# A change to a kernel

A Trainium2 kernel in Tile for eight cores. Each change is traced through the code before it is run; then its result is given, and at the end why.

## The inputs

From the reference program:

~~~python
kernel_name = 'mk_decoder_postln_d1_seqx_r8_d47cce'
~~~

The reference program's inputs, by name, type and shape, before any split over the cores:

~~~text
x: bfloat16 [16, 128, 256]
ctx_512: bfloat16 [16, 128, 64]
L0_xattn_Wq: bfloat16 [256, 256]
L0_xattn_Wkv_expand: bfloat16 [512, 64]
L0_xattn_Wout: bfloat16 [256, 256]
L0_ffn_gate_w: bfloat16 [256, 32]
L0_ffn_w_gate: bfloat16 [32, 256, 96]
L0_ffn_w_up: bfloat16 [32, 256, 96]
L0_ffn_w_down: bfloat16 [32, 96, 256]
~~~

## The kernel

This version passes the check below. Lines that stand in the diff are not repeated here, as marked.

~~~python
import ml_dtypes
import numpy as np
import concourse.bass as bass
from concourse import mybir
BF = mybir.dt.bfloat16
F32 = mybir.dt.float32
ALU = mybir.AluOpType
ACTF = mybir.ActivationFunctionType
AX = mybir.AxisListType
PSUM = bass.MemoryType.PSUM
EPS = 1e-5
def input_shard_spec():
    return {
        "x": (("core_a", "core_b", "hbm"), None, None),
        "ctx_512": (("core_a", "core_b", "hbm"), None, None),
    }
# ... lines 17 to 276 stand in the diff
                        pq[:, oc, :],
                        wqT[:, ic, oc * 128 : oc * 128 + 128],
                        x1T[:, ic, :],
# ... lines 280 to 303 stand in the diff
                        s3[:, h, :], kb[b][:, oc, h0 + h, :], qT[:, oc, :], start=False, stop=False
# ... lines 305 to 460 stand in the diff
~~~

## The check

Each version is built for the chip and then run in the instruction-level simulator with its race detector on. The run must end, and the outputs must be finite and agree with the reference within bounds. A version can fail by a data race, a semaphore race, a deadlock, NaN or inf, wrong values, a read of memory that it has not written, or a refusal by the build. The simulator fills memory that was never written with NaN and refuses most reads of bytes that still belong to an earlier tile. Tile gives a tile its slot at its first write; tiles of one tag take their slots in the order in which the code first writes them, while other ready work may be reordered; a deadlock over slots is found when the kernel is built.

## Change 1, to the kernel above

~~~diff
--- before.py
+++ after.py
@@ -17,260 +17,272 @@
 def _token_of_partition():
     p = np.arange(128)
     return (p // 64) * 64 + 2 * (p % 32) + (p // 32) % 2
+def _pack(parts):
+    off, cols, n = {}, [], 0
+    for k, v in parts.items():
+        off[k] = (n, v.shape[1])
+        n += v.shape[1]
+        cols.append(v)
+    return np.concatenate(cols, 1).astype(ml_dtypes.bfloat16), off
 def _constants():
     tok = _token_of_partition()
     p = np.arange(128)
-    parts = {}
-    parts["ident"] = np.eye(128)
-    parts["causal"] = np.where(p[None, :] > tok[:, None], -1e30, 0.0)
-    tri = np.zeros((128, 129))
-    tri[:, :128] = tok[:, None] < tok[None, :]
-    tri[:, 128] = 1.0
-    parts["tri"] = tri
-    sel = np.zeros((128, 16, 128))
-    for h in range(16):
-        sel[h, h] = 1.0
-    parts["sel"] = sel.reshape(128, -1)
-    eb = np.zeros((128, 8, 4, 32))
-    for e in range(32):
-        eb[e, e // 4, e % 4] = 1.0
-    parts["eb"] = eb.reshape(128, -1)
     hm = (p[:, None] // 16 == np.arange(8)[None, :]).astype(float)
     xbm = np.zeros((128, 2, 4, 32))
     for par in range(2):
         for m in range(4):
             xbm[:, par, m, :] = hm[:, 2 * m + par][:, None]
-    parts["xbm"] = xbm.reshape(128, -1)
     vbm = np.zeros((128, 2, 2, 4, 2, 16))
     for par in range(2):
         for m in range(4):
             vbm[32 * m : 32 * m + 32, par, :, m, par, :] = 1.0
-    parts["vbm"] = vbm.reshape(128, -1)
-    parts["vone"] = (p[:, None] // 32 == np.arange(4)[None, :]).astype(float)
-    off, cols = {}, []
-    n = 0
-    for k, v in parts.items():
-        off[k] = (n, v.shape[1])
-        n += v.shape[1]
-        cols.append(v)
-    return np.concatenate(cols, 1).astype(ml_dtypes.bfloat16), off, hm.astype(np.float32)
+    tri = np.zeros((128, 129))
+    tri[:, :128] = tok[:, None] < tok[None, :]
+    tri[:, 128] = 1.0
+    first = {"ident": np.eye(128), "xbm": xbm.reshape(128, -1)}
+    second = {
+        "vbm": vbm.reshape(128, -1),
+        "vone": (p[:, None] // 32 == np.arange(4)[None, :]).astype(float),
+        "causal": np.where(p[None, :] > tok[:, None], -1e30, 0.0),
+        "tri": tri,
+    }
+    sel = np.zeros((32, 16, 128))
+    for h in range(16):
+        sel[h, h] = 1.0
+    eb = np.zeros((32, 8, 4, 32))
+    for e in range(32):
+        eb[e, e // 4, e % 4] = 1.0
+    third = {"sel": sel.reshape(32, -1), "eb": eb.reshape(32, -1)}
+    return [_pack(q) for q in (first, second, third)], hm.astype(np.float32)
 def kernel(tc, ins, outs):
     nc = tc.nc
     out = outs[0]
     x, ctx = ins["x"], ins["ctx_512"]
     wq, wkv, wo = ins["L0_xattn_Wq"], ins["L0_xattn_Wkv_expand"], ins["L0_xattn_Wout"]
     gw, wgate, wup, wdown = (ins["L0_ffn_" + k] for k in ("gate_w", "w_gate", "w_up", "w_down"))
-    cnp, coff, hm_np = _constants()
-    cdram = nc.inline_tensor(cnp, name="cpack")
+    ENG = mybir.EngineType
+    packs, hm_np = _constants()
+    cdram = [nc.inline_tensor(p, name=f"cpack{i}") for i, (p, _) in enumerate(packs)]
     hdram = nc.inline_tensor(hm_np, name="hpack")
     pref = np.zeros((8, 2, 16), np.float32)
     for r in range(8):
         for b in range(2):
             pref[r, b, : 2 * r + b] = 1.0
     pdram = nc.inline_tensor(pref.reshape(8, 32), name="ppack")
-    pid = nc.sync.partition_id()
     with (
         tc.sbuf_pool(name="const", bufs=1) as cp,
-        tc.sbuf_pool(name="work", bufs=2) as wp,
-        tc.psum_pool(name="ps", bufs=8) as pp,
+        tc.psum_pool(name="ps", bufs=1) as pp,
     ):
-        def ps(shape, dtype=F32, name="ps"):
-            return pp.tile(shape, dtype, tag="bank", name=name)
-        xb = [cp.tile([128, 256], BF, name=f"xb{b}") for b in range(2)]
-        xv = [cp.tile([128, 4, 256], BF, name=f"xv{b}") for b in range(2)]
-        for b in range(2):
+        uid = [0]
+        def bank(k, shape, dtype=F32):
+            uid[0] += 1
+            return pp.tile(shape, dtype, name=f"ps{uid[0]}", offset=2048 * k)
+        def sb(shape, dtype, name):
+            return cp.tile(shape, dtype, name=name)
+        xb = [sb([128, 256], BF, f"xb{b}") for b in range(2)]
+        cpk = [sb(list(p.shape), BF, f"cpk{i}") for i, (p, _) in enumerate(packs)]
+        def load_x(b):
             for s in range(2):
                 v = x[b, s * 64 : s * 64 + 64, :].rearrange("(i par) c -> par i c", par=2)
-                for par in range(2):
-                    g = 2 * s + par
-                    nc.sync.dma_start(out=xb[b][g * 32 : g * 32 + 32, :], in_=v[par])
-        cpk = cp.tile([128, cnp.shape[1]], BF, name="cpk")
-        nc.scalar.dma_start(out=cpk[:], in_=cdram[:, :])
-        hm = cp.tile([128, 8], F32, name="hm")
-        nc.scalar.dma_start(out=hm[:], in_=hdram[:, :])
-        ctxs = cp.tile([128, 2, 64], BF, name="ctxs")
+                nc.sync.dma_start(out=xb[b][s * 64 : s * 64 + 64, :], in_=v)
+        load_x(0)
+        nc.scalar.dma_start(out=cpk[0][:], in_=cdram[0][:, :])
+        load_x(1)
+        ctxs = sb([128, 2, 64], BF, "ctxs")
         nc.scalar.dma_start(out=ctxs[:], in_=ctx[:, :, :].rearrange("b s c -> s b c"))
-        wkvn = cp.tile([128, 4, 2, 64], BF, name="wkvn")
-        for d in range(2):
-            nc.scalar.dma_start(out=wkvn[:, :, d, :], in_=wkv[:, :].rearrange("(a p) c -> p a c", p=128))
-        for b in range(2):
+        xv = [sb([128, 4, 256], BF, f"xv{b}") for b in range(2)]
+        def load_xv(b):
             v = x[b].rearrange("(s j par) c -> j s (par c)", s=2, par=2)
             for m in range(4):
                 nc.sync.dma_start(
                     out=xv[b][m * 32 : m * 32 + 32, :, :].rearrange("j (s p) c -> j s (p c)", s=2), in_=v
                 )
-        wqn = cp.tile([128, 2, 256], BF, name="wqn")
-        nc.scalar.dma_start(out=wqn[:], in_=wq[:, :].rearrange("(a p) c -> p a c", p=128))
-        won = cp.tile([128, 2, 256], BF, name="won")
-        nc.scalar.dma_start(out=won[:], in_=wo[:, :].rearrange("(a p) c -> p a c", p=128))
-        gws = cp.tile([128, 2, 32], BF, name="gws")
-        nc.scalar.dma_start(out=gws[:], in_=gw[:, :].rearrange("(p c) e -> p c e", c=2))
-        prf = cp.tile([32, 2, 16], F32, name="prf")
-        nc.sync.dma_start(
+        wkvn = sb([128, 4, 64], BF, "wkvn")
+        nc.scalar.dma_start(out=wkvn[:], in_=wkv[:, :].rearrange("(a p) c -> p a c", p=128))
+        load_xv(0)
+        nc.sync.dma_start(out=cpk[1][:], in_=cdram[1][:, :])
+        wqn = sb([128, 2, 256], BF, "wqn")
+        nc.sync.dma_start(out=wqn[:], in_=wq[:, :].rearrange("(a p) c -> p a c", p=128))
+        load_xv(1)
+        nc.sync.dma_start(out=cpk[2][:], in_=cdram[2][:, :])
+        hm = sb([128, 8], F32, "hm")
+        nc.gpsimd.dma_start(out=hm[:], in_=hdram[:, :])
+        won = sb([128, 2, 256], BF, "won")
+        nc.sync.dma_start(out=won[:], in_=wo[:, :].rearrange("(a p) c -> p a c", p=128))
+        gws = sb([128, 2, 32], BF, "gws")
+        nc.sync.dma_start(out=gws[:], in_=gw[:, :].rearrange("(p c) e -> p c e", c=2))
+        pid = nc.gpsimd.partition_id()
+        prf = sb([32, 2, 16], F32, "prf")
+        nc.gpsimd.dma_start(
             out=prf[:].rearrange("e b t -> e (b t)"),
             in_=pdram[bass.ds(pid, 1), :].to_broadcast([32, 32]),
         )
-        wgs = cp.tile([128, 2, 3072], BF, name="wgs")
-        wus = cp.tile([128, 2, 3072], BF, name="wus")
-        wds = cp.tile([128, 8, 3, 256], BF, name="wds")
-        for q in range(4):
-            e0 = q * 8
+        wgs = sb([128, 2, 3072], BF, "wgs")
+        wus = sb([128, 2, 3072], BF, "wus")
+        wds = sb([128, 8, 3, 256], BF, "wds")
+        for q in range(2):
+            e0 = q * 16
             for ws, wd in ((wgs, wgate), (wus, wup)):
                 for c in range(2):
                     nc.sync.dma_start(
-                        out=ws[:, c, e0 * 96 : e0 * 96 + 768].rearrange("p (e i) -> p e i", i=96),
-                        in_=wd[e0 : e0 + 8].rearrange("e (p c) i -> c p e i", c=2)[c],
+                        out=ws[:, c, e0 * 96 : e0 * 96 + 1536].rearrange("p (e i) -> p e i", i=96),
+                        in_=wd[e0 : e0 + 16].rearrange("e (p c) i -> c p e i", c=2)[c],
                     )
         nc.sync.dma_start(
             out=wds[:].rearrange("p t k h -> p t (k h)"),
             in_=wdown[:, :, :].rearrange("e i h -> (e i h)").rearrange("(t p f) -> p t f", t=8, p=128),
         )
-        def C(name, p=128):
-            o, w = coff[name]
-            return cpk[:p, o : o + w]
-        ident = C("ident")
-        causal = C("causal")
+        def C(i, name, p=128):
+            o, w = packs[i][1][name]
+            return cpk[i][:p, o : o + w]
+        ident = C(0, "ident")
+        causal = C(1, "causal")
         identb = ident.unsqueeze(1).to_broadcast([128, 4, 128])
         causalb = causal.unsqueeze(1).to_broadcast([128, 4, 128])
-        mhalf = cp.tile([128, 1], F32, name="mhalf")
+        xbm = C(0, "xbm").rearrange("p (r m i) -> p r m i", r=2, m=4)
+        vbm = C(1, "vbm").rearrange("p (r c f) -> p r c f", r=2, c=2)
+        sel = C(2, "sel", 16).rearrange("p (h k) -> p h k", h=16)
+        eb = C(2, "eb", 32).rearrange("e (t f) -> e t f", t=8)
+        mhalf = sb([128, 1], F32, "mhalf")
         nc.gpsimd.memset(mhalf[:], -0.5)
-        p0 = ps([128, 128], BF)
-        nc.tensor.transpose(p0[:], ctxs[:].rearrange("s b c -> s (b c)"), ident)
-        ctxT = cp.tile([128, 128], BF, name="ctxT")
-        nc.vector.tensor_copy(ctxT[:], p0[:])
-        p1 = ps([128, 4, 128], BF)
-        for a in range(4):
-            nc.tensor.transpose(p1[:, a, :], wkvn[:, a].rearrange("p d c -> p (d c)"), ident)
-        wkvT = cp.tile([128, 512], BF, name="wkvT")
-        nc.vector.tensor_copy(wkvT[:], p1[:].rearrange("p a f -> p (a f)"))
-        def transposed_weight(wn, name):
-            wt = cp.tile([128, 2, 256], BF, name=name)
-            for ic in range(2):
-                pt = ps([128, 256], BF)
-                for oc in range(2):
-                    nc.tensor.transpose(
-                        pt[:, oc * 128 : oc * 128 + 128], wn[:, oc, ic * 128 : ic * 128 + 128], ident
-                    )
-                nc.scalar.copy(wt[:, ic, :], pt[:])
-            return wt
-        kb, vaug = [], []
-        for b in range(2):
-            r = slice(b * 64, b * 64 + 64)
-            kt = wp.tile([128, 2, 128], BF, name="kt")
-            pk = ps([128, 2, 128])
-            for oc in range(2):
-                nc.tensor.matmul(
-                    pk[:, oc, :], wkvT[r, oc * 128 : oc * 128 + 128], ctxT[r, :], start=True, stop=True
-                )
-            nc.scalar.copy(kt[:], pk[:])
-            kbt = cp.tile([128, 2, 8, 128], BF, name=f"kb{b}")
-            for h in range(8):
-                nc.gpsimd.tensor_scalar(kbt[:, :, h, :], kt[:], hm[:, h : h + 1], None, ALU.mult)
-            kb.append(kbt)
-            pv = ps([128, 256])
-            nc.tensor.matmul(pv[:], ctxT[r, :], wkvT[r, 256:512], start=True, stop=True)
-            va = cp.tile([128, 16, 17], BF, name=f"va{b}")
-            nc.gpsimd.memset(va[:, :, 16:17], 1.0)
-            nc.scalar.copy(va[:, :, 0:16], pv[:].rearrange("p (h c) -> p h c", h=16))
-            vaug.append(va)
-        wqT = transposed_weight(wqn, "wqT")
-        woT = transposed_weight(won, "woT")
-        vbm = C("vbm").rearrange("p (r f) -> p r f", r=2)
-        vb = []
-        for b in range(2):
-            t = cp.tile([128, 4, 2, 132], BF, name=f"vb{b}")
-            for g in range(4):
-                for c in range(2):
-                    nc.gpsimd.tensor_tensor(
-                        t[:, g, c, 0:128],
-                        xv[b][:, g, c * 128 : c * 128 + 128],
-                        vbm[:, g % 2, c * 128 : c * 128 + 128],
-                        ALU.mult,
-                    )
-                    nc.gpsimd.tensor_copy(t[:, g, c, 128:132], C("vone"))
-            vb.append(t)
         def layernorm(z, o, tag):
-            st = wp.tile([128, 6], F32, name="st" + tag)
+            st = sb([128, 6], F32, "st" + tag)
             nc.vector.bn_stats(st[:], z)
-            ag = wp.tile([128, 2], F32, name="ag" + tag)
+            ag = sb([128, 2], F32, "ag" + tag)
             nc.vector.bn_aggr(ag[:], st[:])
-            ve = wp.tile([128, 1], F32, name="ve" + tag)
-            nc.gpsimd.tensor_scalar(ve[:], ag[:, 1:2], EPS, None, ALU.add)
-            rs = wp.tile([128, 1], F32, name="rs" + tag)
+            ve = sb([128, 1], F32, "ve" + tag)
+            nc.vector.tensor_scalar(ve[:], ag[:, 1:2], EPS, None, ALU.add)
+            rs = sb([128, 1], F32, "rs" + tag)
             nc.gpsimd.tensor_tensor(rs[:], ve[:], mhalf[:], ALU.pow)
             nc.vector.tensor_scalar(o, z, ag[:, 0:1], rs[:], ALU.subtract, ALU.mult)
-        x2T = cp.tile([128, 2, 256], BF, name="x2T")
-        x2n, wt_sb, msel, pos = [], [], [], []
-        cnt = cp.tile([32, 2], F32, name="cnt")
-        for b in range(2):
-            pxt = ps([128, 2, 128], BF)
+        x1n = [None, None]
+        def self_attention(b):
+            k0 = 3 * b
+            pxt = bank(k0, [128, 2, 128], BF)
             for c in range(2):
                 nc.tensor.transpose(pxt[:, c, :], xb[b][:, c * 128 : c * 128 + 128], ident)
-            xT = wp.tile([128, 2, 128], BF, name="xT")
+            xT = sb([128, 2, 128], BF, f"xT{b}")
             nc.scalar.copy(xT[:], pxt[:])
-            xB = wp.tile([128, 2, 4, 4, 32], BF, name="xB")
-            xbm = C("xbm").rearrange("p (r m i) -> p r m i", r=2, m=4)
-            for c in range(2):
-                for g in range(4):
-                    nc.vector.tensor_tensor(
-                        xB[:, c, g],
-                        xT[:, c, g * 32 : g * 32 + 32].unsqueeze(1).to_broadcast([128, 4, 32]),
-                        xbm[:, g % 2],
-                        ALU.mult,
-                    )
-            s1 = ps([128, 8, 32])
+            xB = sb([128, 2, 2, 2, 4, 32], BF, f"xB{b}")
+            xTv = xT[:].rearrange("p c (s r i) -> p (c s) r i", s=2, r=2)
+            xBv = xB[:].rearrange("p c s r m i -> p (c s) r m i")
+            for par in range(2):
+                nc.vector.tensor_tensor(
+                    xBv[:, :, par],
+                    xTv[:, :, par, :].unsqueeze(2).to_broadcast([128, 4, 4, 32]),
+                    xbm[:, par].unsqueeze(1).to_broadcast([128, 4, 4, 32]),
+                    ALU.mult,
+                )
+            s1 = bank(k0 + 1, [128, 8, 32])
             for c in range(2):
                 for g in range(4):
                     nc.tensor.matmul(
                         s1[g * 32 : g * 32 + 32, c * 4 : c * 4 + 4, :].rearrange("p m j -> p (m j)"),
                         xT[:, c, g * 32 : g * 32 + 32],
-                        xB[:, c, g].rearrange("p m i -> p (m i)"),
+                        xB[:, c, g // 2, g % 2].rearrange("p m i -> p (m i)"),
                         start=True,
                         stop=True,
                     )
-            m1 = wp.tile([128, 8], F32, name="m1")
+            m1 = sb([128, 8], F32, f"m1{b}")
             nc.vector.tensor_reduce(m1[:], s1[:], AX.X, ALU.max)
-            s1s = wp.tile([128, 8, 32], F32, name="s1s")
+            s1s = sb([128, 8, 32], F32, f"s1s{b}")
             nc.vector.tensor_tensor(
                 s1s[:], s1[:], m1[:].unsqueeze(2).to_broadcast([128, 8, 32]), ALU.subtract
             )
-            p1t = wp.tile([128, 256], BF, name="p1t")
+            p1t = sb([128, 256], BF, f"p1t{b}")
             nc.scalar.activation(p1t[:], s1s[:].rearrange("p m j -> p (m j)"), ACTF.Exp, scale=0.25)
-            ppt = ps([128, 2, 128], BF)
+            vb = sb([128, 4, 2, 132], BF, f"vb{b}")
+            for par in range(2):
+                nc.vector.tensor_tensor(
+                    vb[:, par::2, :, 0:128],
+                    xv[b][:, par::2, :].rearrange("p s (c f) -> p s c f", c=2),
+                    vbm[:, par].unsqueeze(1).to_broadcast([128, 2, 2, 128]),
+                    ALU.mult,
+                )
+            nc.vector.tensor_copy(
+                vb[:, :, :, 128:132].rearrange("p g c f -> p (g c) f"),
+                C(1, "vone").unsqueeze(1).to_broadcast([128, 8, 4]),
+            )
+            ppt = bank(k0 + 2, [128, 2, 128], BF)
             for c in range(2):
                 nc.tensor.transpose(ppt[:, c, :], p1t[:, c * 128 : c * 128 + 128], ident)
-            pT = wp.tile([128, 2, 128], BF, name="pT")
+            pT = sb([128, 2, 128], BF, f"pT{b}")
             nc.scalar.copy(pT[:], ppt[:])
-            o1 = ps([128, 2, 132])
+            o1 = bank(k0, [128, 2, 132])
             for c in range(2):
                 for g in range(4):
                     nc.tensor.matmul(
                         o1[g * 32 : g * 32 + 32, c, :],
                         pT[:, c, g * 32 : g * 32 + 32],
-                        vb[b][:, g, c, :],
+                        vb[:, g, c, :],
                         start=True,
                         stop=True,
                     )
-            r1 = wp.tile([128, 2, 4], F32, name="r1")
+            r1 = sb([128, 2, 4], F32, f"r1{b}")
             nc.vector.reciprocal(r1[:], o1[:, :, 128:132])
-            a1 = wp.tile([128, 2, 4, 32], F32, name="a1")
-            for c in range(2):
-                nc.vector.tensor_tensor(
-                    a1[:, c],
-                    o1[:, c, 0:128].rearrange("p (m f) -> p m f", m=4),
-                    r1[:, c].unsqueeze(2).to_broadcast([128, 4, 32]),
-                    ALU.mult,
-                )
-            z1 = wp.tile([128, 256], F32, name="z1")
+            a1 = sb([128, 2, 4, 32], F32, f"a1{b}")
+            nc.vector.tensor_tensor(
+                a1[:],
+                o1[:, :, 0:128].rearrange("p c (m f) -> p c m f", m=4),
+                r1[:].unsqueeze(3).to_broadcast([128, 2, 4, 32]),
+                ALU.mult,
+            )
+            z1 = sb([128, 256], F32, f"z1{b}")
             nc.vector.tensor_tensor(z1[:], a1[:].rearrange("p c m f -> p (c m f)"), xb[b][:], ALU.add)
-            x1n = wp.tile([128, 256], BF, name="x1n")
-            layernorm(z1[:], x1n[:], "1")
-            px1 = ps([128, 2, 128], BF)
-            for c in range(2):
-                nc.tensor.transpose(px1[:, c, :], x1n[:, c * 128 : c * 128 + 128], ident)
-            x1T = wp.tile([128, 2, 128], BF, name="x1T")
+            x1n[b] = sb([128, 256], BF, f"x1n{b}")
+            layernorm(z1[:], x1n[b][:], f"1{b}")
+        kb = [sb([128, 2, 8, 128], BF, f"kb{b}") for b in range(2)]
+        vaug = [sb([128, 16, 17], BF, f"va{b}") for b in range(2)]
+        for b in range(2):
+            nc.gpsimd.memset(vaug[b][:, :, 16:17], 1.0)
+        wqT = sb([128, 2, 256], BF, "wqT")
+        woT = sb([128, 2, 256], BF, "woT")
+        kvT = {}
+        def transposed_weight(wn, wt, k):
+            pt = bank(k, [128, 2, 256], BF)
+            for ic in range(2):
+                for oc in range(2):
+                    nc.tensor.transpose(
+                        pt[:, ic, oc * 128 : oc * 128 + 128], wn[:, oc, ic * 128 : ic * 128 + 128], ident
+                    )
+            nc.scalar.copy(wt[:], pt[:])
+        def prep_kv_weights():
+            p0 = bank(6, [64, 2, 128], BF)
+            for b in range(2):
+                nc.tensor.transpose(p0[:, b, :], ctxs[:, b, :], ident)
+            ctxT = sb([64, 2, 128], BF, "ctxT")
+            nc.scalar.copy(ctxT[:], p0[:])
+            p1 = bank(7, [64, 4, 128], BF)
+            for a in range(4):
+                nc.tensor.transpose(p1[:, a, :], wkvn[:, a], ident)
+            wkvT = sb([64, 512], BF, "wkvT")
+            nc.scalar.copy(wkvT[:], p1[:].rearrange("p a f -> p (a f)"))
+            kvT["c"], kvT["w"] = ctxT, wkvT
+        def prep_kv(b):
+            ctxT, wkvT = kvT["c"], kvT["w"]
+            pk = bank(6, [128, 2, 128])
+            for oc in range(2):
+                nc.tensor.matmul(
+                    pk[:, oc, :], wkvT[:, oc * 128 : oc * 128 + 128], ctxT[:, b, :], start=True, stop=True
+                )
+            kt = sb([128, 2, 128], BF, f"kt{b}")
+            nc.scalar.copy(kt[:], pk[:])
+            for h in range(8):
+                nc.vector.tensor_scalar(kb[b][:, :, h, :], kt[:], hm[:, h : h + 1], None, ALU.mult)
+            pv = bank(7, [128, 256])
+            nc.tensor.matmul(pv[:], ctxT[:, b, :], wkvT[:, 256:512], start=True, stop=True)
+            nc.scalar.copy(vaug[b][:, :, 0:16], pv[:].rearrange("p (h c) -> p h c", h=16))
+        x2n = [None, None]
+        x2T = [sb([128, 2, 128], BF, f"x2T{b}") for b in range(2)]
+        last_exp = []
+        def cross_attention(b):
+            k0 = 3 * b
+            px1 = bank(k0 + 1, [128, 2, 128], BF)
+            for c in range(2):
+                nc.tensor.transpose(px1[:, c, :], x1n[b][:, c * 128 : c * 128 + 128], ident)
+            x1T = sb([128, 2, 128], BF, f"x1T{b}")
             nc.scalar.copy(x1T[:], px1[:])
-            pq = ps([128, 2, 128])
+            pq = bank(k0 + 2, [128, 2, 128])
             for oc in range(2):
                 for ic in range(2):
                     nc.tensor.matmul(
@@ -280,24 +292,23 @@
                         start=ic == 0,
                         stop=ic == 1,
                     )
-            qT = wp.tile([128, 2, 128], BF, name="qT")
+            qT = sb([128, 2, 128], BF, f"qT{b}")
             nc.scalar.copy(qT[:], pq[:])
-            negm = wp.tile([128, 16], BF, name="negm")
+            negm = sb([128, 16], BF, f"negm{b}")
             for hg in range(4):
                 oc, h0 = hg // 2, (hg % 2) * 4
-                s2 = ps([128, 4, 128])
+                s2 = bank(k0 + hg % 3, [128, 4, 128])
                 nc.tensor.matmul(s2[:], ident, causalb, start=True, stop=False)
                 nc.tensor.matmul(s2[:], qT[:, oc, :], kb[b][:, oc, h0 : h0 + 4, :], start=False, stop=True)
                 nc.vector.tensor_reduce(negm[:, hg * 4 : hg * 4 + 4], s2[:], AX.X, ALU.max, negate=True)
-            pm = ps([16, 128], BF)
+            pm = bank(k0 + 1, [16, 128], BF)
             nc.tensor.transpose(pm[:], negm[:], ident)
-            nmT = wp.tile([16, 128], BF, name="nmT")
+            nmT = sb([16, 128], BF, f"nmT{b}")
             nc.vector.tensor_copy(nmT[:], pm[:])
-            sel = C("sel", 16).rearrange("p (h k) -> p h k", h=16)
-            o2 = ps([128, 16, 17], name="o2")
+            o2 = bank(k0 + 1, [128, 16, 17])
             for hg in range(4):
                 oc, h0 = hg // 2, (hg % 2) * 4
-                s3 = ps([128, 4, 128])
+                s3 = bank(k0 + 2 * ((hg + 1) % 2), [128, 4, 128])
                 nc.tensor.matmul(s3[:], causal, identb, start=True, stop=False)
                 for h in range(4):
                     nc.tensor.matmul(
@@ -305,156 +316,197 @@
                     )
                 for h in range(4):
                     nc.tensor.matmul(s3[:, h, :], sel[:, hg * 4 + h, :], nmT[:], start=False, stop=h == 3)
-                et = wp.tile([128, 4, 128], BF, name="et", bufs=4)
-                nc.scalar.activation(et[:], s3[:], ACTF.Exp, scale=0.25)
+                et = sb([128, 4, 128], BF, f"et{b}{hg}")
+                i = nc.scalar.activation(et[:], s3[:], ACTF.Exp, scale=0.25)
+                last_exp.append(i)
                 for h in range(4):
                     nc.tensor.matmul(
                         o2[:, hg * 4 + h, :], et[:, h, :], vaug[b][:, hg * 4 + h, :], start=True, stop=True
                     )
-            r2 = wp.tile([128, 16], F32, name="r2")
+            r2 = sb([128, 16], F32, f"r2{b}")
             nc.vector.reciprocal(r2[:], o2[:, :, 16])
-            a2 = wp.tile([128, 16, 16], BF, name="a2")
+            a2 = sb([128, 16, 16], BF, f"a2{b}")
             nc.vector.tensor_tensor(
                 a2[:], o2[:, :, 0:16], r2[:].unsqueeze(2).to_broadcast([128, 16, 16]), ALU.mult
             )
-            pa = ps([128, 2, 128], BF)
+            pa = bank(k0 + 2, [128, 2, 128], BF)
             a2f = a2[:].rearrange("p h c -> p (h c)")
             for c in range(2):
                 nc.tensor.transpose(pa[:, c, :], a2f[:, c * 128 : c * 128 + 128], ident)
-            aT = wp.tile([128, 2, 128], BF, name="aT")
+            aT = sb([128, 2, 128], BF, f"aT{b}")
             nc.scalar.copy(aT[:], pa[:])
-            po = ps([128, 256])
+            po = bank(k0, [128, 256])
             for c in range(2):
                 nc.tensor.matmul(po[:], aT[:, c, :], woT[:, c, :], start=c == 0, stop=c == 1)
-            z2 = wp.tile([128, 256], F32, name="z2")
-            nc.vector.tensor_tensor(z2[:], po[:], x1n[:], ALU.add)
-            x2 = cp.tile([128, 256], BF, name=f"x2_{b}")
-            layernorm(z2[:], x2[:].rearrange("t (p c) -> t p c", c=2).rearrange("t p c -> t (p c)"), "2")
-            x2n.append(x2)
-            px2 = ps([128, 2, 128], BF)
+            z2 = sb([128, 256], F32, f"z2{b}")
+            nc.vector.tensor_tensor(z2[:], po[:], x1n[b][:], ALU.add)
+            x2 = sb([128, 256], BF, f"x2_{b}")
+            layernorm(z2[:], x2[:], f"2{b}")
+            x2n[b] = x2
+            px2 = bank(k0 + 1, [128, 2, 128], BF)
             for c in range(2):
                 nc.tensor.transpose(px2[:, c, :], x2[:].rearrange("t (p c) -> t c p", c=2)[:, c, :], ident)
-            nc.scalar.copy(x2T[:, :, b * 128 : b * 128 + 128], px2[:])
-            pl = ps([128, 32])
-            for c in range(2):
-                nc.tensor.matmul(
-                    pl[:], x2T[:, c, b * 128 : b * 128 + 128], gws[:, c, :], start=c == 0, stop=c == 1
-                )
-            lg = wp.tile([128, 32], F32, name="lg")
+            nc.scalar.copy(x2T[b][:], px2[:])
+        cnt = sb([32, 2], F32, "cnt")
+        wt_sb, pos = [None, None], [None, None]
+        def router(b):
+            k0 = 3 * b
+            pl = bank(k0 + 2, [128, 32])
+            for c in range(2):
+                nc.tensor.matmul(pl[:], x2T[b][:, c, :], gws[:, c, :], start=c == 0, stop=c == 1)
+            lg = sb([128, 32], F32, f"lg{b}")
             nc.vector.tensor_copy(lg[:], pl[:])
-            mx = wp.tile([128, 8], F32, name="mx")
+            mx = sb([128, 8], F32, f"mx{b}")
             nc.vector.max(mx[:], lg[:])
-            rep = wp.tile([128, 32], F32, name="rep")
+            rep = sb([128, 32], F32, f"rep{b}")
             nc.vector.match_replace(rep[:], mx[:], lg[:], -3e38)
-            ms = wp.tile([128, 32], BF, name="ms")
+            ms = sb([128, 32], BF, f"ms{b}")
             nc.vector.tensor_tensor(ms[:], rep[:], lg[:], ALU.not_equal)
-            lm = wp.tile([128, 32], F32, name="lm")
+            pps = bank(k0 + 2, [32, 129])
+            nc.tensor.matmul(pps[:], ms[:], C(1, "tri"), start=True, stop=True)
+            nc.vector.tensor_copy(cnt[:, b : b + 1], pps[:, 128:129])
+            pos[b] = sb([32, 128], F32, f"pos{b}")
+            nc.vector.tensor_copy(pos[b][:], pps[:, 0:128])
+            lm = sb([128, 32], F32, f"lm{b}")
             nc.vector.tensor_scalar(lm[:], lg[:], mx[:, 0:1], None, ALU.subtract)
-            ee = wp.tile([128, 32], F32, name="ee")
-            nc.scalar.activation(ee[:], lm[:], ACTF.Exp)
-            em = wp.tile([128, 32], F32, name="em")
-            es = wp.tile([128, 1], F32, name="es")
+            th = sb([128, 32], F32, f"th{b}")
+            nc.scalar.activation(th[:], lm[:], ACTF.Tanh, scale=0.5)
+            dn = sb([128, 32], F32, f"dn{b}")
+            nc.vector.tensor_scalar(dn[:], th[:], -1.0, 1.0, ALU.mult, ALU.add)
+            rd = sb([128, 32], F32, f"rd{b}")
+            nc.vector.reciprocal(rd[:], dn[:])
+            ee = sb([128, 32], F32, f"ee{b}")
+            nc.vector.scalar_tensor_tensor(ee[:], th[:], 1.0, rd[:], ALU.add, ALU.mult)
+            em = sb([128, 32], F32, f"em{b}")
+            es = sb([128, 1], F32, f"es{b}")
             nc.vector.scalar_tensor_tensor(em[:], ee[:], 1.0, ms[:], ALU.mult, ALU.mult, accum_out=es[:])
-            er = wp.tile([128, 1], F32, name="er")
+            er = sb([128, 1], F32, f"er{b}")
             nc.vector.reciprocal(er[:], es[:])
-            wr = wp.tile([128, 32], BF, name="wr")
+            wr = sb([128, 32], BF, f"wr{b}")
             nc.vector.tensor_scalar(wr[:], em[:], er[:], None, ALU.mult)
-            pw = ps([32, 128], BF)
+            pw = bank(k0 + 2, [32, 128], BF)
             nc.tensor.transpose(pw[:], wr[:], ident)
-            wtt = cp.tile([32, 128], BF, name=f"wtt{b}")
-            nc.scalar.copy(wtt[:], pw[:])
-            wt_sb.append(wtt)
-            pps = ps([32, 129])
-            nc.tensor.matmul(pps[:], ms[:], C("tri"), start=True, stop=True)
-            pos_sb = cp.tile([32, 128], F32, name=f"pos{b}")
-            nc.vector.tensor_copy(pos_sb[:], pps[:, 0:128])
-            nc.vector.tensor_copy(cnt[:, b : b + 1], pps[:, 128:129])
-            pos.append(pos_sb)
-        call = cp.tile([32, 8, 2], F32, name="call")
-        with tc.collective(replica_groups=[list(range(8))], shared_outs=[call[:]], sems=1) as cc:
-            (recv,) = cc.sems
-            inc = cc.remote_dma_broadcast_einops(call[:], cnt[:], remote_sem=recv, repeat="R p f -> S p R f")
-            cc.wait_inc(recv, inc, acquire=[call[:]])
-        cm = cp.tile([32, 2, 16], F32, name="cm")
-        nc.vector.tensor_tensor(
-            cm[:],
-            call[:].rearrange("e r b -> e (r b)").unsqueeze(1).to_broadcast([32, 2, 16]),
-            prf[:],
-            ALU.mult,
-        )
-        base = cp.tile([32, 2], F32, name="base")
-        nc.vector.tensor_reduce(base[:], cm[:], AX.X, ALU.add)
-        thr = cp.tile([32, 2], F32, name="thr")
-        nc.vector.tensor_scalar(thr[:], base[:], -1.0, 1024.0, ALU.mult, ALU.add)
-        wtf = cp.tile([32, 2, 128], BF, name="wtf")
-        for b in range(2):
-            nc.vector.scalar_tensor_tensor(
-                wtf[:, b, :], pos[b][:], thr[:, b : b + 1], wt_sb[b][:], ALU.is_lt, ALU.mult
-            )
-        wbs = cp.tile([128, 8, 256], BF, name="wbs")
-        eb = C("eb", 32).rearrange("e (t f) -> e t f", t=8)
-        h2 = cp.tile([128, 8, 3, 256], BF, name="h2")
-        h3 = cp.tile([128, 8, 3, 256], BF, name="h3")
+            wt_sb[b] = sb([32, 128], BF, f"wtt{b}")
+            nc.scalar.copy(wt_sb[b][:], pw[:])
         def wslice(w, t, k, c):
             return w[:, c, t * 384 + k : t * 384 + k + 382 : 3]
-        for j in range(12):
-            pg = ps([128, 2, 256], name="pg")
-            pu = ps([128, 2, 256], name="pu")
-            for w, pt in ((wgs, pg), (wus, pu)):
-                for a in range(2):
-                    t, k = divmod(2 * j + a, 3)
-                    for c in range(2):
-                        nc.tensor.matmul(
-                            pt[:, a, :], wslice(w, t, k, c), x2T[:, c, :], start=c == 0, stop=c == 1
-                        )
-            sg = wp.tile([128, 512], BF, name="sg", bufs=3)
-            nc.scalar.activation(sg[:], pg[:].rearrange("p a f -> p (a f)"), ACTF.Silu)
+        h2 = [sb([128, 8, 3, 128], BF, f"h2_{b}") for b in range(2)]
+        h3 = [sb([128, 8, 3, 128], BF, f"h3_{b}") for b in range(2)]
+        silu_n = [0]
+        def experts_up(b):
+            h2f = h2[b][:].rearrange("p t k f -> p (t k f)")
+            for j in range(6):
+                kg, ku = ((6, 7), (0, 1))[silu_n[0] % 2]
+                silu_n[0] += 1
+                pg = bank(kg, [128, 4, 128])
+                pu = bank(ku, [128, 4, 128])
+                for w, pt in ((wgs, pg), (wus, pu)):
+                    for a in range(4):
+                        t, k = divmod(4 * j + a, 3)
+                        for c in range(2):
+                            nc.tensor.matmul(
+                                pt[:, a, :], wslice(w, t, k, c), x2T[b][:, c, :], start=c == 0, stop=c == 1
+                            )
+                sg = sb([128, 512], BF, f"sg{b}{j}")
+                i = nc.scalar.activation(sg[:], pg[:].rearrange("p a f -> p (a f)"), ACTF.Silu)
+                tc.add_manual_dep(
+                    i.ins,
+                    last_exp[-1].ins.name,
+                    mybir.DependencyInfo(mybir.DependencyClass.NoSync, mybir.DependencyReason.DATA),
+                    reason="one table switch",
+                )
+                nc.vector.tensor_tensor(
+                    h2f[:, j * 512 : j * 512 + 512], sg[:], pu[:].rearrange("p a f -> p (a f)"), ALU.mult
+                )
+        wbs = sb([128, 8, 256], BF, "wbs")
+        def exchange_counts():
+            call = sb([32, 8, 2], F32, "call")
+            with tc.collective(replica_groups=[list(range(8))], shared_outs=[call[:]], sems=1) as cc:
+                (recv,) = cc.sems
+                inc = cc.remote_dma_broadcast_einops(
+                    call[:], cnt[:], remote_sem=recv, repeat="R p f -> S p R f"
+                )
+                cc.wait_inc(recv, inc, acquire=[call[:]])
+            cm = sb([32, 2, 16], F32, "cm")
             nc.vector.tensor_tensor(
-                h2[:].rearrange("p t k f -> p (t k f)")[:, j * 512 : j * 512 + 512],
-                sg[:],
-                pu[:].rearrange("p a f -> p (a f)"),
+                cm[:],
+                call[:].rearrange("e r b -> e (r b)").unsqueeze(1).to_broadcast([32, 2, 16]),
+                prf[:],
                 ALU.mult,
             )
-        for tt in range(4):
-            pwb = ps([128, 2, 256], name="pwb")
-            for a in range(2):
-                nc.tensor.matmul(
-                    pwb[:, a, :],
-                    eb[:, 2 * tt + a, :],
-                    wtf[:].rearrange("e b s -> e (b s)"),
-                    start=True,
-                    stop=True,
-                )
-            nc.scalar.copy(wbs[:, 2 * tt : 2 * tt + 2, :], pwb[:])
-        py = [ps([128, 256], name=f"py{b}") for b in range(2)]
-        for t in range(8):
-            nc.vector.tensor_tensor(
-                h3[:, t], h2[:, t], wbs[:, t, :].unsqueeze(1).to_broadcast([128, 3, 256]), ALU.mult
-            )
-            for k in range(3):
-                for b in range(2):
+            base = sb([32, 2], F32, "base")
+            nc.vector.tensor_reduce(base[:], cm[:], AX.X, ALU.add)
+            thr = sb([32, 2], F32, "thr")
+            nc.vector.tensor_scalar(thr[:], base[:], -1.0, 1024.0, ALU.mult, ALU.add)
+            wtf = sb([32, 2, 128], BF, "wtf")
+            for b in range(2):
+                nc.vector.scalar_tensor_tensor(
+                    wtf[:, b, :], pos[b][:], thr[:, b : b + 1], wt_sb[b][:], ALU.is_lt, ALU.mult
+                )
+            for tt in range(4):
+                pwb = bank(3 + tt % 2, [128, 2, 256])
+                for a in range(2):
                     nc.tensor.matmul(
-                        py[b][:],
-                        h3[:, t, k, b * 128 : b * 128 + 128],
-                        wds[:, t, k, :],
-                        start=t == 0 and k == 0,
-                        stop=t == 7 and k == 2,
-                    )
-        mine = cp.tile([128, 512], BF, name="mine")
-        for b in range(2):
-            z3 = wp.tile([128, 256], F32, name="z3")
-            nc.vector.tensor_tensor(z3[:], py[b][:], x2n[b][:], ALU.add)
-            layernorm(z3[:], mine[:, b * 256 : b * 256 + 256], "3")
-        every = cp.tile([128, 8, 512], BF, name="every")
-        with tc.collective(replica_groups=[list(range(8))], shared_outs=[every[:]], sems=1) as cc:
-            (recv,) = cc.sems
-            inc = cc.remote_dma_broadcast_einops(every[:], mine[:], remote_sem=recv, repeat="R p f -> S p R f")
-            cc.wait_inc(recv, inc, acquire=[every[:]])
-        ov = out[:, :, :].rearrange("n (s i par) c -> s par i n c", s=2, par=2)
-        for s in range(2):
-            for par in range(2):
-                g = 2 * s + par
-                (nc.sync if par else nc.scalar).dma_start(
-                    out=ov[s, par],
-                    in_=every[g * 32 : g * 32 + 32].rearrange("p r (b c) -> p (r b) c", b=2),
-                )
+                        pwb[:, a, :],
+                        eb[:, 2 * tt + a, :],
+                        wtf[:].rearrange("e b s -> e (b s)"),
+                        start=True,
+                        stop=True,
+                    )
+                nc.scalar.copy(wbs[:, 2 * tt : 2 * tt + 2, :], pwb[:])
+        ov = out[:, :, :].rearrange("(r b) (s i par) c -> b s par i r c", b=2, s=2, par=2)
+        def experts_down(b):
+            py = bank(5 if b else 2, [128, 256])
+            for tt in range(4):
+                nc.vector.tensor_tensor(
+                    h3[b][:, 2 * tt : 2 * tt + 2],
+                    h2[b][:, 2 * tt : 2 * tt + 2],
+                    wbs[:, 2 * tt : 2 * tt + 2, b * 128 : b * 128 + 128]
+                    .unsqueeze(2)
+                    .to_broadcast([128, 2, 3, 128]),
+                    ALU.mult,
+                )
+                for t in (2 * tt, 2 * tt + 1):
+                    for k in range(3):
+                        nc.tensor.matmul(
+                            py[:],
+                            h3[b][:, t, k, :],
+                            wds[:, t, k, :],
+                            start=t == 0 and k == 0,
+                            stop=t == 7 and k == 2,
+                        )
+            return py
+        def finish(b, py):
+            mine = sb([128, 256], BF, f"mine{b}")
+            z3 = sb([128, 256], F32, f"z3{b}")
+            nc.vector.tensor_tensor(z3[:], py[:], x2n[b][:], ALU.add)
+            layernorm(z3[:], mine[:], f"3{b}")
+            every = sb([128, 8, 256], BF, f"every{b}")
+            with tc.collective(replica_groups=[list(range(8))], shared_outs=[every[:]], sems=1) as cc:
+                (recv,) = cc.sems
+                inc = cc.remote_dma_broadcast_einops(
+                    every[:], mine[:], remote_sem=recv, repeat="R p f -> S p R f"
+                )
+                cc.wait_inc(recv, inc, acquire=[every[:]])
+            for s in range(2):
+                for par in range(2):
+                    g = 2 * s + par
+                    nc.sync.dma_start(out=ov[b, s, par], in_=every[g * 32 : g * 32 + 32])
+        self_attention(0)
+        prep_kv_weights()
+        prep_kv(0)
+        transposed_weight(wqn, wqT, 6)
+        self_attention(1)
+        transposed_weight(won, woT, 7)
+        cross_attention(0)
+        prep_kv(1)
+        router(0)
+        cross_attention(1)
+        router(1)
+        experts_up(0)
+        exchange_counts()
+        experts_up(1)
+        py0 = experts_down(0)
+        py1 = experts_down(1)
+        finish(0, py0)
+        finish(1, py1)
~~~

### Trace

1. Hunks in order.
 - Constants: split into three packs. Pack 0 holds ident and xbm (128+256 columns), pack 1 holds vbm, vone, causal and tri (512+4+128+129), and pack 2 holds sel and eb on 32 partitions (2048+1024).
 - Pools: "work" goes. Every SBUF tile is a uniquely named tile of "const", bufs=1. PSUM tiles come from `bank(k, ...)` with `offset=2048 * k` and unique names.
 - Loads: two xb DMAs per batch instead of four, regrouped queues, `pid` moved to gpsimd, expert weights in two chunks.
 - Self attention: wider Vector instructions, banks 3b to 3b+2. K/V preparation: 64 partitions, banks 6 and 7.
 - Cross attention: banks 3b to 3b+2, exps recorded in `last_exp`.
 - Router: Tanh replaces Exp, bank 3b+2.
 - Experts: split by batch; banks (6,7) and (0,1), a manual edge, pwb in banks 3 and 4, py in 2 and 5.
 - Output: two collectives with `every0` and `every1`.

2. Constants. Does any view leave its pack? `C(2, "sel", 16)` takes 16 rows of a 32-row tile; `sel[h, h]` with h up to 15 lies inside. `C(2, "eb", 32)` takes all 32. causal and tri come from index 1, ident and xbm from index 0, and each pack has its own DMA into its own tile before the first use. Closed.

3. xb load. `v` is `x[b, s * 64 : ...].rearrange("(i par) c -> par i c", par=2)`, shape [2, 32, 256]; the destination is [64, 256]. Are the elements in the same order? Partition s*64 + par*32 + i receives token s*64 + 2i + par, which is `_token_of_partition` and what the four old DMAs wrote. The counts agree, 16384 each. The destination steps partitions only through dim 0. The ranks differ, though, and elsewhere the code rearranges to equal shapes (prf, xv, wds). The Trainium skill does not say that the two sides need equal shapes; it computes the engine count from each side's own slowest dim. This stays a residual risk of refusal, with no printed line showing one.

4. Self attention shapes. `xBv[:, :, par]` is [128, 4, 4, 32]; the xT operand is [128, 4, 32] unsqueezed and broadcast over m; xbm is broadcast over (c s). That is three free dims. The matmul takes `xB[:, c, g // 2, g % 2]`, and g = 2s + r matches the xT column g*32. For vb, `par::2` selects g = par and par+2, the old `g % 2` mask; vbm has the same contents for both c. vone becomes [128, 8, 4], matching the (g c) view. a1 is [128, 2, 4, 32] on both inputs. All operands start at partition 0, so the quadrant hang does not arise.

5. K/V. Old code used partitions 0-63 and 64-127 with duplicated weights. New: p0 is [64, 2, 128] from `ctxs[:, b, :]` of [128, 64]; wkvT is [64, 512]. Both matmul operands are 64 partitions from 0: pk is 128 by 128 per oc, pv is 128 by 256. kb multiplies by `hm`, F32, loaded by gpsimd before any read; Tile orders it.

6. PSUM banks: does a live tile sit under a later one? For b=0: pxt 0, s1 1, ppt 2, o1 0. pxt is consumed by xT before s1, and o1 needs pT, so bank 0 is free. Cross: px1 1, pq 2, s2 in 0, 1, 2, 0, pm 1, o2 1. nmT reads pm; s3 needs nmT, et needs s3, o2 needs et, so pm is finished. s3 runs 2, 0, 2, 0, missing o2's bank 1. pa 2 needs a2, after all s3; po 0; px2 1 after o2's reads through z2. Router: pl, pps, pw all in 2; lg is copied before ms, and ms feeds pps; cnt and pos copies precede pw in code. b=1 is the same with 3, 4, 5. K/V and weights alternate 6 and 7, each evacuated by the next copy.

7. Expert banks. silu_n 0 gives (6,7), 1 gives (0,1), and trip 11 gives (0,1). Bank 0's earlier tile is po of batch 0, bank 1's is px2; experts_up(0) reads x2T[0], after both. pwb uses 3 and 4, po and px2 of batch 1, finished. py0 in 2 follows pw of batch 0; py1 in 5 follows pw of batch 1. py0 stays live until finish(0), and no later tile uses 2. Fixed offsets under different names rely on dependency tracking by location; the bank function gives explicit offsets, and two engines in one bank are serialized by Tile's bank tracking within a tensor. How overlaps between names are tracked is not printed. Every reuse within the score and projection chains also has a data path where step 6 names one.

8. has_written bits. pg holds four columns groups, each opened with start at c==0 and closed before the next opens. A start clears bits, not data, as the Trainium skill's PSUM page states, so finished groups survive. s3 opens once over all 512 columns. py is alone in its bank.

9. Manual edge. Each Silu names `last_exp[-1]`, the last exp of cross_attention(1), already traced when experts_up(0) runs. The first argument is the Silu, which by position carries the edge. Could it cycle? That exp depends on batch 1 inputs and on no Silu; no bank among 3, 4, 5 is held by pg or pu. Vector and PE work behind the Silu can wait without blocking the exp, since tiles there were written earlier in code. Closed.

10. Router arithmetic. With t = tanh(l/2), (1+t)/(1-t) = exp(l). l is at most 0, so 1-t lies in [1, 2]; no division by zero. l = 0 gives 1; very negative l gives 0. The top entry keeps the sum at least 1, so er is finite. Tanh's small error only moves weights of tiny size.

11. Index layout downstream. `divmod(4 * j + a, 3)`: j=0 covers chunks 0-3, j=3 covers 12-15, j=5 covers 20-23; h2f column j*512 + a*128 is chunk 4j+a in [8, 3, 128]. h3 multiplies by wbs columns b*128, where wtf (b s) put batch b. wds[:, t, k] agrees.

12. Collectives. Each finish has its own semaphore and its own `every`; `cc.wait_inc` precedes the stores. `(r b)` in ov sends rank r, batch b to n = 2r+b, as before. Store shapes are [32, 8, 256] on both sides.

13. Space. Weights 36 KiB, h2 and h3 24, sg 12, et, kb and every 8 each, packs about 8, wbs 4, and the remainder some tens: well under the 208 KiB.

14. Weighing: no certain fault emerged. The riskiest new access is reuse of a bank under a new name at a fixed offset; the copies such as `nc.scalar.copy(xT[:], pxt[:])` ahead of each reuse close it by data order. The unequal ranks of the xb DMA leave some chance of refusal. The forecast is a pass.

Verdict before the run: it passes the check (chance of passing: 69 in 100).

### Result

The version passed the check.

## Why change 1 passed

A near version read memory that it had not written, or went out of bounds:

~~~text
concourse.bass_interp.WorkerFailure: Worker process crashed during simulation: 1 (exit code 1), 2 (exit code 1), 3 (exit code 1), 4 (exit code 1), 5 (exit code 1), 6 (exit code 1), 7 (exit code 1), 8 (exit code 1)
Worker 1 raised RuntimeError: Attempt to read data for sbuf tensor woT_159 (id: 29) accessed memory that's uninitialized
(The other workers' errors are in this exception's `raised`, and on stderr.)
~~~

From that version to this one:

~~~diff
--- before.py
+++ after.py
@@ -498,7 +498,7 @@
         transposed_weight(wqn, wqT, 6)
         self_attention(1)
+        transposed_weight(won, woT, 7)
         cross_attention(0)
         prep_kv(1)
-        transposed_weight(won, woT, 7)
         router(0)
         cross_attention(1)
~~~

The rule comes from how Tile orders work: it records dependencies by tile access as the code is traced, so a read gets a write-to-read edge only from a write that stands earlier. The place most easily broken is the call order at the end, because `woT` is now allocated outside the call that writes it and is read by another call.

`nc.scalar.copy(wt[:], pt[:])` inside `transposed_weight` is its only writer. The readers are `nc.tensor.matmul(po[:], aT[:, c, :], woT[:, c, :], ...)` in `cross_attention`. In this version `transposed_weight(won, woT, 7)` stands before `cross_attention(0)`, so the copy precedes the first read and Tile makes the matmul wait.

The near version has that call after `prep_kv(1)`, hence after `cross_attention(0)`. The first `po` matmul then has no earlier write to wait for. Its message fits: `sbuf tensor woT_159` "accessed memory that's uninitialized", reported by worker 1, with workers 1 to 8 listed as crashed. The message does not name the instruction; by the call order only the `po` matmuls of batch 0 stand before the write. The moved line is the only difference printed. Before change 1 `woT = transposed_weight(won, "woT")` stood before the batch loop, which protected it there. What a chip would read in the near version is not run.

The trace in hindsight. The forecast was right. One sentence of the trace is false as worded: step 14 says that copies ahead of each bank reuse close it by data order. The fourth `s2` of a batch takes the bank of the first (`k0 + hg % 3`), and none of its operands comes from the `tensor_reduce` that read the first, so that reuse rests on Tile's tracking. Steps 5 to 7 carried the pass: the shapes, the banks and the copies that free them.

No step asks who writes `woT` before `cross_attention(0)` reads it. Step 6 touches the two weight calls only as users of banks 6 and 7, and step 14 ranks bank reuse first; the near version broke at call order instead. Step 12 cites `cc.wait_inc` preceding the stores; what orders them is `acquire=[every[:]]`, since the call by default executes nothing.

The doubt of step 3 over unequal DMA ranks is settled for the build and the simulator. Step 7 left open how overlaps between bank names are tracked; the detector reported nothing there.

To carry over. When a change splits a Tile kernel into functions called in a chosen order, check for each tile allocated outside them that the call that writes it stands before the first call that reads it.
